# A change to a kernel

A Trainium2 kernel in raw Bass. Each change is traced through the code before it is run; then its result is given, and at the end why.

## The inputs

The reference program's inputs, by name, type and shape:

~~~text
x: float32 [6250, 256]
src: int32 [200000]
dst: int32 [200000]
L0_gnn_W: float32 [512, 256]
L0_gnn_b: float32 [256]
L0_mix_Wqkv: float32 [256, 768]
L0_mix_Wout: float32 [256, 256]
L0_mix_gamma: float32 [256]
L0_ffn_router_w: float32 [8, 256]
L0_ffn_w1: float32 [8, 256, 256]
L0_ffn_b1: float32 [8, 256]
L0_ffn_w2: float32 [8, 256, 256]
L0_ffn_b2: float32 [8, 256]
~~~

## The kernel

This version passes the check below. Parts that the changes do not touch are left out, as marked.

~~~python
from collections import namedtuple
from contextlib import ExitStack
import concourse.bass as bass
from concourse import mybir
F32 = mybir.dt.float32
F16 = mybir.dt.float16
I32 = mybir.dt.int32
U32 = mybir.dt.uint32
ALU = mybir.AluOpType
ACT = mybir.ActivationFunctionType
AX = mybir.AxisListType
P = 128
NODES = 6250
EDGES = 200000
D = 256
KC = D // P
HEADS = 8
DH = D // HEADS
EXPERTS = 8
LN_EPS = 1e-5
NORM_FLOOR = 1e-12
SCALE = DH ** -0.5
RSQRT_MAGIC = 0x5F3759DF
RSQRT_UNSCALE = -1.0 / 8192
BLOCKS = -(-NODES // P)
LAST_ROWS = NODES - (BLOCKS - 1) * P
NODES_PAD = BLOCKS * P
EDGES_PER_NODE = EDGES // NODES
TILES = BLOCKS * P * EDGES_PER_NODE // P
EDGE_TILES = -(-EDGES // P)
TILE_NODES = P // EDGES_PER_NODE
SETS = 12
GROUP_TILES, GROUP_SPAN = 2, 11
SET_GROUPS = P // GROUP_SPAN
SET_TILES = SET_GROUPS * GROUP_TILES
SET_ROWS = SET_GROUPS * GROUP_SPAN
DENSE_TILES = SETS * SET_TILES
GROUPS_IN_ALL = SETS * SET_GROUPS
KEYS = BLOCKS * GROUP_SPAN
KEY_COLS = KEYS + KEYS % 2
HALF_HI = (range(0, BLOCKS // 2), range(BLOCKS // 2, BLOCKS))
HALF_KEYS = [slice(h.start * GROUP_SPAN, h.stop * GROUP_SPAN) for h in HALF_HI]
BUILD_BUFS = 3
DOH_RING = 8
DOH_BATCH = 4
MULT_CHUNK = 7
GATHER_TILES = EDGE_TILES - DENSE_TILES
ZONE_TILES = 16
ZONES = -(-GATHER_TILES // ZONE_TILES)
ZONE_NODES = ZONE_TILES * TILE_NODES
ZONE_BACK = (P - ZONE_NODES) // 2
SET_NODES = SET_TILES * TILE_NODES
SET_BACK = (P - SET_NODES) // 2
FAR_ZONES = TILES // ZONE_TILES
SUM_COLS = NODES_PAD + P
CHUNK = 7
CHUNKS = BLOCKS // CHUNK
GROUP_CHUNKS = (range(0, 1), range(1, 3), range(3, 5), range(5, 7))
GROUPS = len(GROUP_CHUNKS)
GROUP_MOST = 2 * CHUNK
PIECES = (range(0, 7), range(7, 21), range(21, 35), range(35, 42), range(42, 49))
PIECES_OF = ((0,), (1,), (2,), (3, 4))
RING = 24
OH_RING = 16
OH_BATCH = 4
GATHERS_PER_WAIT = 8
LEAD = 8
HI_ON_VECTOR = 3
FULL_TILES, LAST_EDGES = divmod(EDGES, P)
REACH, GROUP_REACH = (P - 1) / 2, (GROUP_SPAN - 1) / 2
KV_BUFS = 4
LAG = 2
assert BLOCKS == CHUNK * CHUNKS and DENSE_TILES % DOH_BATCH == 0 and DENSE_TILES % DOH_RING == 0
C_EYE = P
C_IOTA = 384
C_MASK = 512
C_COLS = 640
WEIGHT_LOADS = 10
Q_LINKS, SPLIT_LINKS = 3, 1
HEAD_LINKS = 32
ROUTE_LINKS, PICK_LINKS = 9, 7
B1_TILES, B2_TILES = 4, 3
B1_DENSE, B2_DENSE = 2.1, 2.7
BUILD_COST, HI_COST, FINISH_COST = 0.46, 0.23, 0.6
HEAD0_TILES = (4, 4, 8)
MAIN_RATE = 2.6
EARLY_EXPERTS = 6
# ... lines 88 to 91 left out
def zone_start(z):
    return TILE_NODES * (DENSE_TILES + z * ZONE_TILES) - ZONE_BACK
def set_start(s):
    return s * SET_NODES - SET_BACK
def sum_col(node):
    return node + ZONE_BACK
def zone_ends(tiles):
    return [j // ZONE_TILES for j in tiles if j % ZONE_TILES == ZONE_TILES - 1 or j == GATHER_TILES - 1]
def dense_pieces():
    pieces = []
    for s in range(SETS):
        for g in range(SET_GROUPS):
            pieces.append((BUILD_COST, Build(s, g)))
            if g == 2 and s:
                pieces.append((FINISH_COST, Finish(s - 1)))
        for h in range(0, BLOCKS, MULT_CHUNK):
            pieces.append((HI_COST * MULT_CHUNK, Mult(s, range(h, h + MULT_CHUNK))))
    return pieces + [(FINISH_COST, Finish(SETS - 1))]
def plan_b():
    units, pieces, given, spent, tile = [], dense_pieces(), 0.0, 0.0, 0
    for kind, tiles, budget in (("b1", B1_TILES, B1_DENSE), ("b2", B2_TILES, B2_DENSE)):
        for k in range(BLOCKS):
            given += budget
            now = []
            while pieces and spent < given:
                spent += pieces[0][0]
                now.append(pieces.pop(0)[1])
            half = len(now) // 2
            units.append(Unit(kind, k, range(tile, tile + tiles), now[:half], now[half:]))
            tile += tiles
    assert not pieces
    return units, tile
UNITS, B_TILES = plan_b()
B1_UNITS, B2_UNITS = UNITS[:BLOCKS], UNITS[BLOCKS:]
HEAD0_PARTS = [range(B_TILES + sum(HEAD0_TILES[:n]), B_TILES + sum(HEAD0_TILES[:n + 1])) for n in range(3)]
MAIN_TILE = HEAD0_PARTS[-1].stop
MAIN_ZONE = -(-B_TILES // ZONE_TILES) if B_TILES % ZONE_TILES else B_TILES // ZONE_TILES
def main_steps():
    count = [0, 0] + [min(GATHER_TILES - MAIN_TILE, int(MAIN_RATE * k)) for k in range(BLOCKS * EXPERTS - LAG + 1)]
    return [(*divmod(k, EXPERTS), range(MAIN_TILE + count[k], MAIN_TILE + count[k + 1]))
            for k in range(BLOCKS * EXPERTS)]
STEPS = main_steps()
assert STEPS[-1][2].stop == GATHER_TILES
def dense_uses(pieces):
    return [("set", p.set) for p in pieces if isinstance(p, Finish)]
def use_order():
    order = ["base", "place", "flag"]
    for u in B1_UNITS:
        order += [("xn", u.block), *dense_uses(u.before), *dense_uses(u.after)]
        order += [("zone", z) for z in zone_ends(u.tiles)]
    order += ["k_col", "k_row"]
    for u in B2_UNITS:
        order += [*dense_uses(u.before), *dense_uses(u.after)] + [("zone", z) for z in zone_ends(u.tiles)]
    order += [("zone", z) for z in zone_ends(HEAD0_PARTS[0])] + [("q", 0), "context"]
    order += [("zone", z) for part in HEAD0_PARTS[1:] for z in zone_ends(part)] + [("tokens", 0)]
    for m, e, tiles in STEPS:
        if e == 0:
            order.append(("logits", m))
        if e == 1 and m + 1 < BLOCKS:
            order.append(("q", m + 1))
        if e == 2:
            order.append(("combine", m))
        if e == 3:
            order.append(("bias", m))
        order += [("zone", z) for z in zone_ends(tiles)]
        if e == EXPERTS - 1 and m + 1 < BLOCKS:
            order.append(("tokens", m + 1))
    return order
USE = {name: n for n, name in enumerate(use_order())}
HALF_OF = {(s, g, h): (s * SET_GROUPS + g) * 2 + h for s in range(SETS) for g in range(SET_GROUPS) for h in (0, 1)}
def windows_of(b):
    zones = [z for z in range(ZONES) if -P < zone_start(z) - b * P < P]
    sets = [s for s in range(SETS) if -P < set_start(s) - b * P < P]
    return sets, zones
def stand_alone(engine, passed):
    engine.sem_inc(passed, 1)
def gps_kernel(nc, x, src, dst, gnn_w, gnn_b, wqkv, wout, gamma, router_wt, w1, b1t, w2, b2, consts, out):
    with ExitStack() as ctx:
        def sb(name, cols, dt=F32, rows=P):
            return ctx.enter_context(nc.sbuf_tensor("sb_" + name, [rows, cols], dt))
        def bank(name):
            return ctx.enter_context(nc.psum_tensor("ps_" + name, [P, 512], F32))
        def sem(name):
            return ctx.enter_context(nc.semaphore(name))
        table = nc.dram_tensor("xn_table", [NODES_PAD, 2 * D], F16, kind="Internal").ap()
        xnt_dram = nc.dram_tensor("xn_transposed", [BLOCKS * P, D], F32, kind="Internal").ap()
        kv_dram = nc.dram_tensor("keys_values", [NODES_PAD, 2 * D], F32, kind="Internal").ap()
# ... lines 179 to 250 left out
        WE = EXPERTS * KC * D
        w1_sb = arena[:, 0:WE].rearrange("p (e k h) -> p e k h", e=EXPERTS, k=KC)
        w2_sb = arena[:, WE:2 * WE].rearrange("p (e k h) -> p e k h", e=EXPERTS, k=KC)
        def buf(tensor, n, first=0):
            return tensor[:, first + n * D:first + (n + 1) * D]
        def halves(ap):
            return ap.rearrange("p (k c) -> p k c", k=KC)
        def by_head(ap):
            return ap.rearrange("p (h c) -> p h c", h=HEADS)
# ... lines 260 to 287 left out
        PLACE_SLOT = RING - 6
# ... lines 289 to 325 left out
        tile_i = small_i[:, 0:GROUP_MOST]
        top_i = small_i[:, 8:16].bitcast(U32)
        top_ib = small_i[:, 16:24].bitcast(U32)
        const_landed, dst_landed, idx_landed = sem("const_landed"), sem("dst_landed"), sem("idx_landed")
        x_landed = [sem(f"x_landed{c}") for c in range(CHUNKS)]
        weights_landed = sem("weights_landed")
        experts_landed = [sem(f"expert_landed{e}") for e in range(EXPERTS)]
        passed = sem("passed")
        base_made, sums_cleared = sem("base_made"), sem("sums_cleared")
        cleared = sem("cleared")
        place_row_made = sem("place_row_made")
        stats_made = sem("stats_made")
        stat_chain, rstd_made = sem("stat_chain"), sem("rstd_made")
        xn_made, hi_made, lo_made = sem("xn_made"), sem("hi_made"), sem("lo_made")
        rows_stored = sem("rows_stored")
        far_chain, far_reduced, flag_made = sem("far_chain"), sem("far_reduced"), sem("flag_made")
        edge_chain, dist_made, rel_made = sem("edge_chain"), sem("dist_made"), sem("rel_made")
        landed = [sem(f"gather_landed{r}") for r in range(RING)]
        tiles_used = sem("tiles_used")
        onehot_made = sem("onehot_made")
        dense_onehots = sem("dense_onehots")
        half_built, half_evicted = sem("half_built"), sem("half_evicted")
        set_summed, set_copied, set_added = sem("set_summed"), sem("set_copied"), sem("set_added")
        placed = sem("placed")
        zone_copied = sem("zone_copied")
        zone_added = sem("zone_added")
        turn_filled, turn_read = sem("turn_filled"), sem("turn_read")
        pre_idx, pre_landed = sem("pre_idx"), sem("pre_landed")
        pre_chain, pre_onehots, pre_summed = sem("pre_chain"), sem("pre_onehots"), sem("pre_summed")
        pre_copied, pre_turned, pre_added = sem("pre_copied"), sem("pre_turned"), sem("pre_added")
        xb_landed = [sem("xb_landed0"), sem("xb_landed1")]
        xn_copied = sem("xn_copied")
        kv_filled = sem("kv_filled")
        kv_copied = sem("kv_copied")
        xnt_stored = [sem("xnt_stored0"), sem("xnt_stored1")]
        kv_stored = [sem("kv_stored0"), sem("kv_stored1")]
        k_maxed = sem("k_maxed")
# ... lines 363 to 380 left out
        def wait(engine, semaphore, value):
            if value > 0:
                engine.wait_ge(semaphore, value)
        def rows_of(b):
            return LAST_ROWS if b == BLOCKS - 1 else P
        def zone_bank(z):
            return zone_sum[0] if z < MAIN_ZONE else zone_sum[(z - MAIN_ZONE + 1) % 2]
        @block.sync
        def _(sp):
# ... lines 390 to 417 left out
            def load_xb(b):
                sp.dma_start(x_b[b % 2], x[b * P:(b + 1) * P, :]).then_inc(xb_landed[b % 2], 16)
# ... lines 420 to 433 left out
            def load_kv(b):
                n, rows = b % KV_BUFS, rows_of(b)
                keys = kv_dram[b * P:b * P + rows, 0:D]
                values = kv_dram[b * P:b * P + rows, D:2 * D].rearrange("p (k c) -> p k c", k=KC)
                sp.dma_start(k_b[n][0:rows], keys).then_inc(k_landed[n], 16)
                sp.dma_start(v_b[n][0:rows, :, 0:P], values).then_inc(k_landed[n], 16)
            def load_block(b):
                sp.dma_start(xnt[b % 2], xnt_dram[b * P:(b + 1) * P, :]).then_inc(xnt_landed[b % 2], 16)
                sp.dma_start(x_in[b % 2], x[b * P:(b + 1) * P, :]).then_inc(xin_landed[b % 2], 16)
            last_finish = max(u.block for u in B2_UNITS if Finish(SETS - 1) in u.before + u.after)
            def load_expert(e):
                sp.dma_start(w1_sb[:, e, :, :], w1[e].rearrange("(k p) h -> p k h", p=P)).then_inc(experts_landed[e], 16)
                sp.dma_start(w2_sb[:, e, :, :], w2[e].rearrange("(k p) h -> p k h", p=P)).then_inc(experts_landed[e], 16)
# ... lines 447 to 472 left out
        def _(pool):
            ends = P * SET_TILES
            pool.iota(rel_wide[:, 0:DENSE_TILES].bitcast(I32), [[SET_NODES, SETS], [0, SET_TILES]],
                      base=set_start(0), channel_multiplier=0)
            full = (TILES - DENSE_TILES) // ZONE_TILES
            done = DENSE_TILES + full * ZONE_TILES
            pool.iota(rel_wide[:, DENSE_TILES:done].bitcast(I32), [[ZONE_NODES, full], [0, ZONE_TILES]],
                      base=zone_start(0), channel_multiplier=0)
            if done < TILES:
                pool.iota(rel_wide[:, done:TILES].bitcast(I32), [[0, TILES - done]], base=zone_start(full),
                          channel_multiplier=0)
            pool.iota(key_number.bitcast(I32), [[1, KEY_COLS]], base=0, channel_multiplier=0).then_inc(base_made, 1)
            pool.iota(row_number.bitcast(I32), [[1, GROUP_SPAN]], base=0, channel_multiplier=0).then_inc(place_row_made, 1)
            pool.wait_ge(place_row_made, 1)
            pool.tensor_copy(row_float, row_number.bitcast(I32)).then_inc(place_row_made, 1)
            pool.wait_ge(place_row_made, 2)
            pool.wait_ge(far_chain, 1)
            pool.tensor_tensor(
                place_row.rearrange("p (g c) -> p g c", c=GROUP_SPAN),
                rel_wide[0:1, 0:DENSE_TILES:GROUP_TILES].unsqueeze(2).to_broadcast([1, GROUPS_IN_ALL, GROUP_SPAN]),
                row_float.unsqueeze(1).to_broadcast([1, GROUPS_IN_ALL, GROUP_SPAN]),
                ALU.add).then_inc(place_row_made, 1)
            pool.wait_ge(idx_landed, 16)
            pool.wait_ge(cleared, 1)
            pool.wait_ge(rows_stored, 16 * len(PIECES))
            def gather(tile_idx, place, signal):
                pool.indirect_dma_start(ring3[:, place, 0:2 * D], None, table,
                                        bass.IndirectOffsetOnAxis(tile_idx, 0)).then_inc(signal, 16)
            pool.wait_ge(flag_made, 1)
            some_far = pool.value_load(flag[0:1, 0:1], min_val=0, max_val=P * NODES_PAD)
            with pool.If(some_far > 0):
                with pool.Fori(0, FAR_ZONES) as z:
                    pool.wait_ge(pre_summed, z * BLOCKS + 1)
                    pool.tensor_copy(idx_now[:, :],
                                     idx[:, bass.ds(z * ZONE_TILES, ZONE_TILES)]).then_inc(pre_idx, 1)
                    pool.wait_ge(pre_idx, z + 1)
                    stand_alone(pool, passed)
                    for j in range(ZONE_TILES):
                        gather(idx_now[:, j:j + 1], j, pre_landed)
                pool.wait_ge(pre_summed, FAR_ZONES * BLOCKS + 1)
            for j in range(GATHER_TILES):
                if j % GATHERS_PER_WAIT == 0:
                    pool.wait_ge(tiles_used, j + GATHERS_PER_WAIT)
                    stand_alone(pool, passed)
                if j == PLACE_SLOT:
                    pool.wait_ge(cleared, 2)
                gather(idx[:, DENSE_TILES + j:DENSE_TILES + j + 1], j % RING, landed[j % RING])
        @block.tensor
        def _(pe):
            pe.sem_inc(tiles_used, RING)
            pe.sem_inc(expert_filled, len(act_h))
            pe.sem_inc(pre_summed, 1)
            def sum_tiles(tiles):
                for j in tiles:
                    z, place = divmod(j, ZONE_TILES)
                    first, last = place == 0, j in (z * ZONE_TILES + ZONE_TILES - 1, GATHER_TILES - 1)
                    oh, rows = onehot3[:, j % OH_RING, :], ring3[:, j % RING, :]
                    if first:
                        if z == MAIN_ZONE:
                            pe.wait_ge(set_copied, SETS)
                        wait(pe, zone_copied, z if z < MAIN_ZONE else z - 1)
                    pe.wait_ge(landed[j % RING], (j // RING + 1) * 16)
                    pe.wait_ge(onehot_made, j // OH_BATCH + 1)
                    pe.matmul(zone_bank(z)[:, 0:D], oh, rows[:, 0:D], start=first, stop=False, skip_group_check=True)
                    pe.matmul(zone_bank(z)[:, 0:D + 1], oh, rows[:, D:2 * D + 1], start=False, stop=last,
                              skip_group_check=True).then_inc(tiles_used, 1)
            def turn(use, ins):
                pe.wait_ge(turn_read, USE[use])
                for k in range(KC):
                    t = pe.transpose(turned[:, k * P:(k + 1) * P], ins[:, k * P:(k + 1) * P], eye)
                return t
            def turn_zones(tiles):
                for z in zone_ends(tiles):
                    pe.wait_ge(zone_copied, z + 1)
                    turn(("zone", z), zone_sb[z % 2]).then_inc(turn_filled, 1)
            def dense(pieces):
                for p in pieces:
                    if isinstance(p, Build):
                        build_group(p.set * SET_GROUPS + p.group)
                    elif isinstance(p, Mult):
                        multiply(p.set, p.chunk)
                    else:
                        place_set(p.set)
            def build_group(g):
                pe.wait_ge(dense_onehots, g * GROUP_TILES // DOH_BATCH + 1)
                for h in (0, 1):
                    q = g * 2 + h
                    wait(pe, half_evicted, q - BUILD_BUFS + 1)
                    keys = HALF_KEYS[h]
                    for n in range(GROUP_TILES):
                        place = (g * GROUP_TILES + n) % DOH_RING
                        mm = pe.matmul(build[q % BUILD_BUFS][:, 0:keys.stop - keys.start], lo_onehot3[:, place, :],
                                       key_onehot3[:, place, keys], start=n == 0, stop=n == GROUP_TILES - 1,
                                       skip_group_check=True)
                    mm.then_inc(half_built, 1)
            def multiply(s, chunk):
                first_half = chunk.stop <= HALF_HI[0].stop
                pe.wait_ge(half_evicted, (s + 1) * SET_GROUPS * 2 - first_half)
                wait(pe, set_copied, s)
                for h in chunk:
                    pe.matmul(set_sum[0:SET_ROWS, 0:D], adj3[:, h, :], rows16[:, h, 0:D], start=h == 0, stop=False,
                              skip_group_check=True)
                    mm = pe.matmul(set_sum[0:SET_ROWS, 0:D + 1], adj3[:, h, :], rows16[:, h, D:2 * D + 1],
                                   start=False, stop=h == BLOCKS - 1, skip_group_check=True)
                if chunk.stop == BLOCKS:
                    mm.then_inc(set_summed, 1)
            def place_set(s):
                pe.wait_ge(set_copied, s + 1)
                pe.wait_ge(placed, s + 1)
                pe.wait_ge(turn_read, USE["set", s])
                to = place_onehot[s % 2][0:SET_ROWS, :]
                for k in range(KC):
                    pe.matmul(turned[:, k * P:(k + 1) * P], set_sb[0:SET_ROWS, k * P:(k + 1) * P], to,
                              start=True, stop=True, skip_group_check=True)
                pe.matmul(turned[:, D:D + 1], to, set_sb[0:SET_ROWS, D:D + 1], start=True, stop=True,
                          skip_group_check=True).then_inc(turn_filled, 1)
            pe.wait_ge(far_chain, 1)
            pe.matmul(turned[:, 0:GROUPS_IN_ALL], ones[0:1, :], rel_wide[0:1, 0:DENSE_TILES:GROUP_TILES],
                      start=True, stop=True, skip_group_check=True).then_inc(turn_filled, 1)
            pe.wait_ge(place_row_made, 3)
            pe.wait_ge(turn_read, USE["place"])
            for s in range(SETS):
                mm = pe.matmul(turned[0:SET_ROWS, 2 * P + s:2 * P + s + 1],
                               place_row[:, s * SET_ROWS:(s + 1) * SET_ROWS], ones[0:1, 0:1],
                               start=True, stop=True, skip_group_check=True)
            mm.then_inc(turn_filled, 1)
            pe.wait_ge(far_reduced, 1)
            pe.wait_ge(turn_read, USE["flag"])
            pe.matmul(turned[0:1, 0:1], far_max, ones[:, 0:1], start=True, stop=True).then_inc(turn_filled, 1)
            pe.wait_ge(flag_made, 1)
            some_far = pe.value_load(flag[0:1, 0:1], min_val=0, max_val=P * NODES_PAD)
            with pe.If(some_far > 0):
                with pe.Fori(0, FAR_ZONES) as z:
                    pe.wait_ge(pre_landed, (z + 1) * (16 * ZONE_TILES))
                    stand_alone(pe, passed)
                    with pe.Fori(0, BLOCKS) as w:
                        n = z * BLOCKS + w
                        pe.wait_ge(pre_onehots, n + 1)
                        for j in range(ZONE_TILES):
# ... lines 612 to 614 left out
                            mm = pe.matmul(zone_sum[0][:, 0:D + 1], oh, rows[:, D:2 * D + 1], start=False,
                                           stop=j == ZONE_TILES - 1, skip_group_check=True)
                        mm.then_inc(pre_summed, 1)
                        pe.wait_ge(pre_copied, n + 1)
                        pe.wait_ge(pre_added, n + 1)
# ... lines 620 to 624 left out
            def keys_values(b):
                pe.wait_ge(turn_read, USE["xn", b] + 1)
                wait(pe, kv_copied, b - 1)
                for c in range(KC):
                    mm = pe.matmul(kv_bank[b % 2][:, :], halves(xnt_b[b % 2])[:, c, :], w_kv3[:, c, :],
                                   start=c == 0, stop=c == KC - 1)
                mm.then_inc(kv_filled, 1)
            for u in B1_UNITS:
                pe.wait_ge(xn_copied, u.block + 1)
# ... lines 634 to 646 left out
            def add_context(b):
                n, rows = b % KV_BUFS, rows_of(b)
                pe.wait_ge(k_exped, b + 1)
                for c in range(KC):
                    mm = pe.matmul(context[c], k_b[n][0:rows, c * P:(c + 1) * P], v_b[n][0:rows, c, :],
                                   start=False, stop=b == BLOCKS - 1, skip_group_check=True)
                mm.then_inc(context_summed, 1)
            for u in B2_UNITS:
                dense(u.before)
# ... lines 656 to 659 left out
            def project(b):
                pe.wait_ge(xnt_landed[b % 2], b // 2 * 16 + 16)
                wait(pe, proj_read, 2 * b)
                for c in range(KC):
                    mm = pe.matmul(proj[:, :], halves(xnt[b % 2])[:, c, :], w_aq3[:, c, :],
                                   start=c == 0, stop=c == KC - 1)
                mm.then_inc(proj_filled, 1)
            def turn_q(b):
                pe.wait_ge(q_ready, b + 1)
# ... lines 669 to 676 left out
                for n, (start, degrees) in enumerate(parts):
                    move = start - b * P
                    mm = pe.matmul(turned[:, D:D + 1], shifted16[:, P - move:2 * P - move], degrees,
                                   start=n == 0, stop=n == len(parts) - 1, skip_group_check=True)
                mm.then_inc(turn_filled, 1)
            def mix(b):
                pe.wait_ge(turn_read, USE["q", b] + 1)
                pe.wait_ge(proj_read, 2 * b + 1)
                for c in range(KC):
                    pe.matmul(proj[:, 0:D], sums3[:, c, sum_col(b * P):sum_col(b * P) + P], w_nb3[:, c, :],
                              start=c == 0, stop=c == KC - 1, skip_group_check=True)
                for c in range(KC):
                    mm = pe.matmul(proj[:, D:2 * D], halves(q_turned[:, 0:D])[:, c, :], w_mix3[:, c, :],
                                   start=c == 0, stop=c == KC - 1, skip_group_check=True)
                mm.then_inc(proj_filled, 1)
            def turn_tokens(b):
                pe.wait_ge(tokens_ready, b + 1)
                turn(("tokens", b), tokens).then_inc(turn_filled, 1)
            def route(b):
                pe.wait_ge(turn_read, USE["logits", b])
                for c in range(KC):
                    mm = pe.matmul(turned[:, 0:EXPERTS], halves(tokens_t[b % 2])[:, c, :], router3[:, c, :],
                                   start=c == 0, stop=c == KC - 1, skip_group_check=True)
                mm.then_inc(turn_filled, 1)
            def turn_combine(b):
                pe.wait_ge(turn_read, USE["combine", b])
                pe.wait_ge(combine_made, b + 1)
                pe.transpose(turned[0:EXPERTS, 0:P], combine[b % 2], eye).then_inc(turn_filled, 1)
            def add_b2(b):
                pe.wait_ge(turn_read, USE["bias", b])
                pe.matmul(turned[:, 0:D], combine_t, b2_row[:, :], start=True, stop=True,
                          skip_group_check=True).then_inc(turn_filled, 1)
            def up(b, e):
                wait(pe, hidden_act, b * EXPERTS + e - 1)
                if b == 0:
                    pe.wait_ge(experts_landed[e], 32)
                for j in range(KC):
                    for c in range(KC):
                        mm = pe.matmul(hidden[e % 2][:, j * P:(j + 1) * P],
                                       w1_sb[:, e, c, j * P:(j + 1) * P], halves(tokens_t[b % 2])[:, c, :],
                                       start=c == 0, stop=c == KC - 1, skip_group_check=True)
                mm.then_inc(hidden_filled, 1)
            def down(n):
                e = n % EXPERTS
                pe.wait_ge(hidden_act, n + 1)
                wait(pe, expert_added, n - 1)
                for c in range(KC):
                    mm = pe.matmul(expert[e % 2][:, 0:D], halves(act_h[e % len(act_h)])[:, c, :], w2_sb[:, e, c, :],
                                   start=c == 0, stop=c == KC - 1, skip_group_check=True)
                mm.then_inc(expert_filled, 1)
            project(0)
            sum_tiles(HEAD0_PARTS[0])
# ... lines 729 to 735 left out
            for c in range(KC):
                mm = pe.matmul(proj[:, c * D:(c + 1) * D], halves(ctx_t)[:, c, :], w_out3[:, c, :],
                               start=True, stop=True, skip_group_check=True)
            mm.then_inc(mix_filled, 1)
            turn_zones(HEAD0_PARTS[1])
            pe.wait_ge(mix_ready, 1)
# ... lines 742 to 771 left out
        def _(act):
            def clear_sums(n):
                act.wait_ge(lo_made, n + 1)
                last = n == len(PIECES) - 1
                cols = sums[:, PIECES[n].start * D:KC * SUM_COLS if last else PIECES[n].stop * D]
                act.activation(cols, zeros[:, 0:1].to_broadcast([P, cols.shape[1]]),
                               ACT.Copy).then_inc(sums_cleared, 1)
            for g in range(GROUPS):
                act.wait_ge(rstd_made, g + 1)
                for n in PIECES_OF[g]:
                    for b in PIECES[n]:
                        xb = xn_all[:, b, :]
                        ins = act.activation(xb, xb, ACT.Identity, bias=shift[:, b:b + 1], scale=rstd[:, b:b + 1])
                    ins.then_inc(xn_made, 1)
                    if n < HI_ON_VECTOR:
                        act.wait_ge(xn_made, n + 1)
                        act.activation(rows16[:, PIECES[n].start:PIECES[n].stop, 0:D],
                                       xn_all[:, PIECES[n].start:PIECES[n].stop, :], ACT.Copy).then_inc(hi_made, 1)
            for n in range(len(PIECES)):
                clear_sums(n)
            act.wait_ge(flag_made, 1)
            some_far = act.value_load(flag[0:1, 0:1], min_val=0, max_val=P * NODES_PAD)
            with act.If(some_far > 0):
                with act.Fori(0, FAR_ZONES * BLOCKS) as n:
                    act.wait_ge(pre_summed, n + 2)
                    act.wait_ge(pre_added, n + 1)
                    act.activation(zone_sb[0][:, :], zone_sum[0][:, 0:D + 1], ACT.Copy).then_inc(pre_copied, 1)
                act.wait_ge(pre_added, FAR_ZONES * BLOCKS + 1)
            def copy_zones(tiles):
                for z in zone_ends(tiles):
                    act.wait_ge(tiles_used, min((z + 1) * ZONE_TILES, GATHER_TILES) + RING)
                    wait(act, zone_added, z - 1)
                    act.activation(zone_sb[z % 2][:, :], zone_bank(z)[:, 0:D + 1], ACT.Copy).then_inc(zone_copied, 1)
            def dense(pieces):
                for p in pieces:
                    if isinstance(p, Build):
                        for h in (0, 1):
                            q = (p.set * SET_GROUPS + p.group) * 2 + h
                            act.wait_ge(half_built, q + 1)
                            to = adj3[:, HALF_HI[h].start:HALF_HI[h].stop,
                                      p.group * GROUP_SPAN:(p.group + 1) * GROUP_SPAN]
                            keys = HALF_KEYS[h].stop - HALF_KEYS[h].start
                            act.activation(to, build[q % BUILD_BUFS][:, 0:keys].rearrange(
                                "p (h c) -> p h c", c=GROUP_SPAN), ACT.Copy).then_inc(half_evicted, 1)
                    elif isinstance(p, Mult) and p.chunk.stop == BLOCKS:
                        act.wait_ge(set_summed, p.set + 1)
                        if p.set:
                            act.wait_ge(turn_filled, USE["set", p.set - 1] + 1)
                        act.activation(set_sb[0:SET_ROWS, :], set_sum[0:SET_ROWS, 0:D + 1],
                                       ACT.Copy).then_inc(set_copied, 1)
            def make_xn(b):
                act.wait_ge(xb_landed[b % 2], b // 2 * 16 + 16)
                act.activation(xn_b, x_b[b % 2], ACT.Identity, bias=shift[:, b:b + 1],
                               scale=rstd[:, b:b + 1]).then_inc(xn_copied, 1)
# ... lines 826 to 840 left out
            def exp_keys(b):
                n, rows = b % KV_BUFS, rows_of(b)
                act.wait_ge(k_shifted, b + 1)
                act.activation(k_b[n][0:rows], k_b[n][0:rows], ACT.Exp).then_inc(k_exped, 1)
            exp_keys(0)
            for u in B2_UNITS:
# ... lines 847 to 851 left out
            def exp_q(b):
                act.wait_ge(proj_read, 2 * b + 1)
                act.activation(q_soft, q_soft, ACT.Exp).then_inc(q_exped, 1)
            def copy_q(b):
                act.wait_ge(turn_filled, USE["q", b] + 1)
                act.activation(q_turned, turned[:, 0:D + 1], ACT.Copy).then_inc(turn_read, 1)
            def copy_tokens(b):
                act.wait_ge(turn_filled, USE["tokens", b] + 1)
                act.activation(tokens_t[b % 2], turned[:, 0:D], ACT.Copy).then_inc(turn_read, 1)
            def gelu(b, e):
                act.wait_ge(hidden_filled, b * EXPERTS + e + 1)
                act.wait_ge(expert_filled, b * EXPERTS + e + 1)
                for j in range(KC):
                    ins = act.activation(halves(act_h[e % len(act_h)])[:, j, :], hidden[e % 2][:, j * P:(j + 1) * P],
                                         ACT.Gelu, bias=b1_col[:, e * KC + j:e * KC + j + 1])
                ins.then_inc(hidden_act, 1)
# ... lines 868 to 892 left out
        def _(dve):
            dve.sem_inc(pre_added, 1)
            class Chain:
                def __init__(self, done, before, links=0):
                    self.done, self.before, self.links = done, before, links
                def link(self, ins, meanwhile=None):
                    self.links += 1
                    ins.then_inc(self.done, 1)
                    if meanwhile:
                        next(meanwhile, None)
                    dve.wait_ge(self.done, self.before + self.links)
            def rsqrt(chain, v, y, h, bits, meanwhile=None):
                chain.link(dve.tensor_scalar(bits, v.bitcast(I32), 1, None, ALU.logical_shift_right), meanwhile)
                chain.link(dve.tensor_scalar(y.bitcast(I32), bits, -1.0, float(RSQRT_MAGIC), ALU.mult, ALU.add),
                           meanwhile)
                for _ in range(3):
                    chain.link(dve.tensor_tensor(h, v, y, ALU.mult), meanwhile)
                    chain.link(dve.scalar_tensor_tensor(out=h, in0=h, scalar=-0.5, in1=y, op0=ALU.mult,
                                                        op1=ALU.mult), meanwhile)
                    chain.link(dve.scalar_tensor_tensor(out=y, in0=h, scalar=1.5, in1=y, op0=ALU.add,
                                                        op1=ALU.mult), meanwhile)
# ... lines 914 to 946 left out
            def take_stats(g):
                blocks = [b for c in GROUP_CHUNKS[g] for b in range(c * CHUNK, (c + 1) * CHUNK)]
                for n, b in enumerate(blocks):
                    if b % CHUNK == 0:
                        dve.wait_ge(x_landed[b // CHUNK], 16)
                    ins = dve.bn_stats(stats[g % 2][:, 6 * n:6 * n + 6], xn_all[:, b, :])
                    if b == blocks[-1]:
                        ins.then_inc(stats_made, 1)
                    yield
            def measure_groups():
                by_group = (P, GROUPS_IN_ALL, GROUP_TILES)
                dve.wait_ge(turn_filled, USE["base"] + 1)
                dve.scalar_tensor_tensor(
                    out=group_rel.rearrange("p (g t) -> p g t", t=GROUP_TILES),
                    in0=rel_wide[:, 0:DENSE_TILES].rearrange("p (g t) -> p g t", t=GROUP_TILES), scalar=-GROUP_REACH,
                    in1=turned[:, 0:GROUPS_IN_ALL].unsqueeze(2).to_broadcast(by_group),
                    op0=ALU.add, op1=ALU.subtract).then_inc(turn_read, 1)
                dve.wait_ge(turn_read, USE["base"] + 1)
                dve.scalar_tensor_tensor(out=group_out, in0=group_rel, scalar=-1.0, in1=group_rel, op0=ALU.mult,
                                         op1=ALU.max).then_inc(dist_made, 1)
# ... lines 967 to 987 left out
            def make_lo(n):
                piece = slice(PIECES[n].start, PIECES[n].stop)
                dve.wait_ge(hi_made, n + 1)
                dve.tensor_tensor(rows16[:, piece, D:2 * D], xn_all[:, piece, :], rows16[:, piece, 0:D],
                                  ALU.subtract).then_inc(lo_made, 1)
# ... lines 993 to 1025 left out
            def make_onehot(place, rel_col):
                return dve.tensor_scalar(onehot3[:, place, :], iota16[:, :], rel_col, None, ALU.is_equal)
            some_far = dve.value_load(flag[0:1, 0:1], min_val=0, max_val=P * NODES_PAD)
            with dve.If(some_far > 0):
                dve.wait_ge(sums_cleared, len(PIECES))
                dve.tensor_scalar(dist, dist, REACH, None, ALU.is_gt).then_inc(far_chain, 1)
                dve.wait_ge(far_chain, 2)
# ... lines 1033 to 1055 left out
            dve.tensor_scalar(rel_pairs, rel_wide.unsqueeze(2).to_broadcast([P, TILES, 2]), REACH, None,
                              ALU.add).then_inc(rel_made, 1)
            dve.wait_ge(turn_filled, USE["place"] + 1)
            dve.memset(ring3[:, PLACE_SLOT:RING, 2 * D:2 * D + 1], 1.0).then_inc(cleared, 1)
            dve.tensor_copy(shifted16[:, :], cst[:, 0:3 * P])
            dve.wait_ge(rel_made, 1)
            def compare(to, numbers, pairs, cols):
                tiles = to.shape[1]
                return dve.tensor_tensor(
                    to.rearrange("p t (c two) -> p t c two", two=2),
                    numbers.rearrange("p (c two) -> p c two", two=2).unsqueeze(1).to_broadcast(
                        [P, tiles, cols // 2, 2]),
                    pairs.unsqueeze(2).to_broadcast([P, tiles, cols // 2, 2]), ALU.is_equal)
            def make_onehots(j):
                if j >= GATHER_TILES:
                    return
                tiles = min(OH_BATCH, GATHER_TILES - j)
                place = j % OH_RING
                dve.wait_ge(tiles_used, j + tiles + RING - OH_RING)
                compare(onehot3[:, place:place + tiles, :], iota16[:, :],
                        rel_pairs[:, DENSE_TILES + j:DENSE_TILES + j + tiles, :], P).then_inc(onehot_made, 1)
            def onehots(tiles):
                for j in tiles:
                    if j % OH_BATCH == 0:
                        make_onehots(j + LEAD)
                        yield
            for j in range(0, LEAD, OH_BATCH):
                make_onehots(j)
            dve.wait_ge(idx_landed, 16)
            dve.tensor_scalar(src_hi.bitcast(I32), idx[:, 0:DENSE_TILES], 7, None, ALU.logical_shift_right)
            dve.tensor_scalar(src_lo.bitcast(I32), idx[:, 0:DENSE_TILES], P - 1, None, ALU.bitwise_and)
            dve.tensor_tensor(group_rel, group_out, group_rel, ALU.add).then_inc(edge_chain, 1)
            dve.wait_ge(edge_chain, 2)
            dve.tensor_copy(lo_pairs3, src_lo.bitcast(I32).unsqueeze(2).to_broadcast([P, DENSE_TILES, 2]))
            dve.scalar_tensor_tensor(out=src_hi, in0=src_hi.bitcast(I32), scalar=float(GROUP_SPAN), in1=group_rel,
                                     op0=ALU.mult, op1=ALU.add).then_inc(edge_chain, 1)
            dve.wait_ge(edge_chain, 3)
# ... lines 1093 to 1095 left out
            def make_dense_onehots(n):
                t = n * DOH_BATCH
                if t >= DENSE_TILES:
                    return
                place = t % DOH_RING
                if t >= DOH_RING:
                    dve.wait_ge(half_built, (t + DOH_BATCH - DOH_RING) // GROUP_TILES * 2)
                compare(lo_onehot3[:, place:place + DOH_BATCH, :], iota16[:, :], lo_pairs3[:, t:t + DOH_BATCH, :], P)
                compare(key_onehot3[:, place:place + DOH_BATCH, :], iota_key[:, :],
                        rel_pairs[:, t:t + DOH_BATCH, :], KEY_COLS).then_inc(dense_onehots, 1)
# ... lines 1106 to 1108 left out
            def dense(pieces):
                for p in pieces:
                    if isinstance(p, Build):
                        t = (p.set * SET_GROUPS + p.group + 1) * GROUP_TILES
                        if t % DOH_BATCH == 0:
                            make_dense_onehots(t // DOH_BATCH - 1 + dense_lead)
                    elif isinstance(p, Mult):
                        if p.chunk.start == 0:
                            if p.set >= 2:
                                dve.wait_ge(turn_filled, USE["set", p.set - 2] + 1)
                            dve.tensor_scalar(place_onehot[p.set % 2][0:SET_ROWS, :], iota_w[0:SET_ROWS],
                                              place_col[0:SET_ROWS, p.set:p.set + 1], None,
                                              ALU.is_equal).then_inc(placed, 1)
                    else:
                        add_set(p.set)
            def add_set(s):
                dve.wait_ge(turn_filled, USE["set", s] + 1)
                wait(dve, set_added, s)
                first = sum_col(set_start(s))
                window = sums3[:, :, first:first + P]
                dve.tensor_copy(set_deg[:, s:s + 1], turned[:, D:D + 1])
                dve.tensor_tensor(window, turned3, window, ALU.add).then_inc(set_added, 1)
                dve.wait_ge(set_added, s + 1)
                stand_alone(dve, turn_read)
            def add_zones(tiles):
                for z in zone_ends(tiles):
                    dve.wait_ge(turn_filled, USE["zone", z] + 1)
                    wait(dve, zone_added, z)
                    first = sum_col(zone_start(z))
                    window = sums3[:, :, first:first + P]
                    dve.tensor_tensor(window, turned3, window, ALU.add).then_inc(turn_read, 1)
                    dve.tensor_copy(zone_deg[:, z:z + 1], zone_sb[z % 2][:, D:D + 1]).then_inc(zone_added, 1)
                    dve.wait_ge(turn_read, USE["zone", z] + 1)
            dve.memset(k_max, -3.0e38).then_inc(k_maxed, 1)
            def max_keys(b):
                dve.wait_ge(kv_copied, b + 1)
                dve.wait_ge(k_maxed, b + 1)
                dve.tensor_tensor(k_max, k_max, kv_b[b % 2][:, 0:D], ALU.max).then_inc(k_maxed, 1)
            dve.wait_ge(sums_cleared, len(PIECES))
            for u in B1_UNITS:
                for _ in onehots(u.tiles):
# ... lines 1150 to 1171 left out
            def shift_keys(b):
                n, rows = b % KV_BUFS, rows_of(b)
                dve.wait_ge(k_landed[n], b // KV_BUFS * 32 + 32)
                dve.tensor_tensor(k_b[n][0:rows], k_b[n][0:rows], k_max_row[0:rows],
                                  ALU.subtract).then_inc(k_shifted, 1)
# ... lines 1177 to 1187 left out
            def split_projection(b):
                chain = Chain(q_chain, b * Q_LINKS)
                dve.wait_ge(proj_filled, 2 * b + 1)
                dve.tensor_tensor(self_part, proj[:, 0:D], bias_row[:, :], ALU.add)
                chain.link(dve.tensor_reduce(q_max, by_head(proj[:, D:2 * D]), AX.X, ALU.max))
                dve.tensor_tensor(by_head(q_soft), by_head(proj[:, D:2 * D]),
                                  q_max.unsqueeze(2).to_broadcast([P, HEADS, DH]),
                                  ALU.subtract).then_inc(proj_read, 1)
                assert chain.links == SPLIT_LINKS
            def soften_q(b):
                chain = Chain(q_chain, b * Q_LINKS, SPLIT_LINKS)
                dve.wait_ge(q_exped, b + 1)
                chain.link(dve.tensor_reduce(q_sum, by_head(q_soft), AX.X, ALU.add))
                chain.link(dve.reciprocal(q_sum, q_sum))
                dve.tensor_tensor(by_head(q_soft), by_head(q_soft),
                                  q_sum.unsqueeze(2).to_broadcast([P, HEADS, DH]), ALU.mult).then_inc(q_ready, 1)
            def invert_degrees(b, meanwhile=None):
                chain = Chain(head_chain, b * HEAD_LINKS)
                dve.wait_ge(turn_read, USE["q", b] + 1)
                chain.link(dve.tensor_tensor(inv_deg, q_turned[:, D:D + 1], far_deg[:, b:b + 1], ALU.add), meanwhile)
                chain.link(dve.tensor_scalar(inv_deg, inv_deg, 1.0, None, ALU.max), meanwhile)
                chain.link(dve.reciprocal(inv_deg, inv_deg), meanwhile)
                return chain
            def take_parts(b, chain, meanwhile=None):
                dve.wait_ge(proj_filled, 2 * b + 2)
                dve.scalar_tensor_tensor(out=g_out, in0=proj[:, 0:D], scalar=inv_deg, in1=self_part,
                                         op0=ALU.mult, op1=ALU.add)
                chain.link(dve.bn_stats(st6, proj[:, D:2 * D]), meanwhile)
                stand_alone(dve, passed)
                chain.link(dve.bn_aggr(mv, st6), meanwhile)
                dve.scalar_tensor_tensor(out=mixed, in0=proj[:, D:2 * D], scalar=mv[:, 0:1], in1=gamma_row[:, :],
                                         op0=ALU.subtract, op1=ALU.mult).then_inc(proj_read, 1)
            def find_norms(b, chain, meanwhile=None):
                chain.link(dve.tensor_scalar(g_out, g_out, 0.0, None, ALU.max), meanwhile)
                chain.link(dve.tensor_tensor_reduce(g_square, g_out, g_out, 1.0, 0.0, ALU.mult, ALU.add,
                                                    sq_var[:, 0:1]), meanwhile)
                chain.link(dve.tensor_scalar(sq_var[:, 1:2], mv[:, 1:2], LN_EPS, None, ALU.add), meanwhile)
                rsqrt_scaled(chain, sq_var, inv_norms, h2, small_i[:, 24:26], meanwhile)
                dve.tensor_scalar(inv_norms[:, 1:2], inv_norms[:, 1:2], RSQRT_UNSCALE, None, ALU.mult)
                chain.link(dve.tensor_scalar(inv_norms[:, 0:1], inv_norms[:, 0:1], RSQRT_UNSCALE, 1.0 / NORM_FLOOR,
                                             ALU.mult, ALU.min), meanwhile)
            def join_parts(b, chain, meanwhile=None):
                dve.wait_ge(xin_landed[b % 2], b // 2 * 16 + 16)
                chain.link(dve.scalar_tensor_tensor(out=partly, in0=g_out, scalar=inv_norms[:, 0:1],
                                                    in1=x_in[b % 2], op0=ALU.mult, op1=ALU.add), meanwhile)
                chain.link(dve.scalar_tensor_tensor(out=x_mid, in0=mixed, scalar=inv_norms[:, 1:2], in1=partly,
                                                    op0=ALU.mult, op1=ALU.add), meanwhile)
                chain.link(dve.bn_stats(st6b, x_mid), meanwhile)
                stand_alone(dve, passed)
                chain.link(dve.bn_aggr(mvb, st6b), meanwhile)
                chain.link(dve.tensor_scalar(var_b, mvb[:, 1:2], LN_EPS, None, ALU.add), meanwhile)
            def make_tokens(b, chain, meanwhile=None):
                rsqrt_scaled(chain, var_b, inv_b, h_b, small_i[:, 26:27], meanwhile)
                chain.link(dve.tensor_scalar(inv_b, inv_b, RSQRT_UNSCALE, None, ALU.mult), meanwhile)
                dve.tensor_scalar(tokens, x_mid, mvb[:, 0:1], inv_b, ALU.subtract, ALU.mult).then_inc(tokens_ready, 1)
            def start_output(b, chain):
                dve.wait_ge(tokens_ready, b + 1)
                wait(dve, out_stored[b % 2], b // 2 * 16)
                chain.link(dve.tensor_tensor(out_sb[b % 2], x_mid, tokens, ALU.add))
                assert chain.links == HEAD_LINKS
# ... lines 1248 to 1265 left out
            def weigh(b):
                chain = Chain(route_chain, b * ROUTE_LINKS, PICK_LINKS)
                dve.wait_ge(tanh_made, b + 1)
                dve.tensor_scalar(route1, tanh_gap, 0.5, 0.5, ALU.mult, ALU.add)
                chain.link(dve.tensor_scalar(route2, tanh_gap, -0.5, 0.5, ALU.mult, ALU.add))
                chain.link(dve.tensor_scalar(comb_part, pick1, route1, None, ALU.mult))
                dve.scalar_tensor_tensor(out=combine[b % 2], in0=pick2, scalar=route2, in1=comb_part,
                                         op0=ALU.mult, op1=ALU.add).then_inc(combine_made, 1)
                assert chain.links == ROUTE_LINKS
                dve.wait_ge(combine_made, b + 1)
            def add_expert(n):
                b, e = divmod(n, EXPERTS)
                dve.wait_ge(expert_filled, n + len(act_h) + 1)
                wait(dve, expert_added, n)
                dve.scalar_tensor_tensor(out=out_sb[b % 2], in0=expert[e % 2][:, 0:D],
                                         scalar=combine[b % 2][:, e:e + 1], in1=out_sb[b % 2],
                                         op0=ALU.mult, op1=ALU.add).then_inc(expert_added, 1)
            def add_bias(b):
                dve.wait_ge(turn_filled, USE["bias", b] + 1)
                dve.wait_ge(expert_added, b * EXPERTS + 1)
                dve.tensor_tensor(out_sb[b % 2], turned[:, 0:D], out_sb[b % 2], ALU.add).then_inc(turn_read, 1)
                dve.wait_ge(turn_read, USE["bias", b] + 1)
# ... lines 1288 to 1356 left out
def constants():
    import numpy as np
    c = np.zeros((P, C_COLS), np.float32)
    c[np.arange(P), C_EYE + np.arange(P)] = 1.0
    c[:, C_IOTA:C_IOTA + P] = np.arange(P)
    c[:, C_MASK:C_MASK + P] = np.kron(np.eye(P // DH), np.ones((DH, DH)))
    return c
def kernel(x, src, dst, L0_gnn_W, L0_gnn_b, L0_mix_Wqkv, L0_mix_Wout, L0_mix_gamma, L0_ffn_router_w,
# ... lines 1365 to 1371 left out
    def by_tile(edges, filler):
        filled = np.concatenate([edges, np.full(spare, filler, edges.dtype)])
        return np.ascontiguousarray(filled.reshape(TILES, P).T)
# ... lines 1375 to 1391 left out
    args = [nc.dram_tensor(name, a.shape, mybir.dt.from_np(a.dtype), kind="ExternalInput").ap()
            for name, a in arrays.items()]
    out = nc.dram_tensor("out", (NODES, D), F32, kind="ExternalOutput").ap()
# ... lines 1395 to 1398 left out
~~~

## The check

Each version is built for the chip and then run in the instruction-level simulator with its race detector on. The run must end, and the outputs must be finite and agree with the reference within bounds. A version can fail by a data race, a semaphore race, a deadlock, NaN or inf, wrong values, a read of memory that it has not written, or a refusal by the build. The simulator fills memory that was never written with NaN and refuses most reads of bytes that still belong to an earlier tile. The race detector takes semaphore waits and drains, with what follows from them, as order. Queue order serves between TensorE's matmuls and transposes, except in the row-tile case below; on another engine it does not order a compute instruction's write after an earlier compute instruction's read, whatever the distance. It also counts as data races, when nothing orders them, two engines on one PSUM bank and 32-partition quadrant, reads included; two matmuls from different row tiles of one tiling mode into one bank and quadrant; and two Pool instructions in which different Q7 cores both read or both write the same 16 partitions, the cores being counted from each operand's start partition. A wait on an engine's compute instruction covers its earlier compute instructions. Most reads of SBUF or PSUM bytes last written under another tensor's name are refused, padding included.

## Change 1, to the kernel above

~~~diff
--- before.py
+++ after.py
@@ -132,6 +132,11 @@
             for k in range(BLOCKS * EXPERTS)]
 STEPS = main_steps()
 assert STEPS[-1][2].stop == GATHER_TILES
+TILE_GROUPS = [t for t in [u.tiles for u in UNITS] + HEAD0_PARTS + [tiles for _, _, tiles in STEPS] if len(t)]
+GROUP_OF_TILE = [n for n, t in enumerate(TILE_GROUPS) for _ in t]
+assert [j for t in TILE_GROUPS for j in t] == list(range(GATHER_TILES))
+def groups_through(tile):
+    return GROUP_OF_TILE[tile] + 1
 def dense_uses(pieces):
     return [("set", p.set) for p in pieces if isinstance(p, Finish)]
 def use_order():
@@ -341,7 +346,7 @@
         far_chain, far_reduced, flag_made = sem("far_chain"), sem("far_reduced"), sem("flag_made")
         edge_chain, dist_made, rel_made = sem("edge_chain"), sem("dist_made"), sem("rel_made")
         landed = [sem(f"gather_landed{r}") for r in range(RING)]
-        tiles_used = sem("tiles_used")
+        groups_used = sem("groups_used")
         onehot_made = sem("onehot_made")
         dense_onehots = sem("dense_onehots")
         half_built, half_evicted = sem("half_built"), sem("half_evicted")
@@ -511,15 +516,14 @@
                         gather(idx_now[:, j:j + 1], j, pre_landed)
                 pool.wait_ge(pre_summed, FAR_ZONES * BLOCKS + 1)
             for j in range(GATHER_TILES):
-                if j % GATHERS_PER_WAIT == 0:
-                    pool.wait_ge(tiles_used, j + GATHERS_PER_WAIT)
+                if j % GATHERS_PER_WAIT == 0 and j >= RING:
+                    pool.wait_ge(groups_used, groups_through(j + GATHERS_PER_WAIT - 1 - RING))
                     stand_alone(pool, passed)
                 if j == PLACE_SLOT:
                     pool.wait_ge(cleared, 2)
                 gather(idx[:, DENSE_TILES + j:DENSE_TILES + j + 1], j % RING, landed[j % RING])
         @block.tensor
         def _(pe):
-            pe.sem_inc(tiles_used, RING)
             pe.sem_inc(expert_filled, len(act_h))
             pe.sem_inc(pre_summed, 1)
             def sum_tiles(tiles):
@@ -534,8 +538,10 @@
                     pe.wait_ge(landed[j % RING], (j // RING + 1) * 16)
                     pe.wait_ge(onehot_made, j // OH_BATCH + 1)
                     pe.matmul(zone_bank(z)[:, 0:D], oh, rows[:, 0:D], start=first, stop=False, skip_group_check=True)
-                    pe.matmul(zone_bank(z)[:, 0:D + 1], oh, rows[:, D:2 * D + 1], start=False, stop=last,
-                              skip_group_check=True).then_inc(tiles_used, 1)
+                    mm = pe.matmul(zone_bank(z)[:, 0:D + 1], oh, rows[:, D:2 * D + 1], start=False, stop=last,
+                                   skip_group_check=True)
+                if len(tiles):
+                    mm.then_inc(groups_used, 1)
             def turn(use, ins):
                 pe.wait_ge(turn_read, USE[use])
                 for k in range(KC):
@@ -799,7 +805,7 @@
                 act.wait_ge(pre_added, FAR_ZONES * BLOCKS + 1)
             def copy_zones(tiles):
                 for z in zone_ends(tiles):
-                    act.wait_ge(tiles_used, min((z + 1) * ZONE_TILES, GATHER_TILES) + RING)
+                    act.wait_ge(groups_used, groups_through(min((z + 1) * ZONE_TILES, GATHER_TILES) - 1))
                     wait(act, zone_added, z - 1)
                     act.activation(zone_sb[z % 2][:, :], zone_bank(z)[:, 0:D + 1], ACT.Copy).then_inc(zone_copied, 1)
             def dense(pieces):
@@ -1071,7 +1077,8 @@
                     return
                 tiles = min(OH_BATCH, GATHER_TILES - j)
                 place = j % OH_RING
-                dve.wait_ge(tiles_used, j + tiles + RING - OH_RING)
+                if j + tiles > OH_RING:
+                    dve.wait_ge(groups_used, groups_through(j + tiles - OH_RING - 1))
                 compare(onehot3[:, place:place + tiles, :], iota16[:, :],
                         rel_pairs[:, DENSE_TILES + j:DENSE_TILES + j + tiles, :], P).then_inc(onehot_made, 1)
             def onehots(tiles):
~~~

### Trace

1. Hunks in order.
 - Module level: `TILE_GROUPS` (non-empty tile ranges of units, head parts and steps), `GROUP_OF_TILE`, an assert, and `groups_through(tile)`.
 - Semaphore `tiles_used` is replaced by `groups_used`.
 - Pool: the gather wait on ring slots becomes a wait on `groups_used`, only for `j >= RING`; the first three waits and their `stand_alone` go.
 - PE: `pe.sem_inc(tiles_used, RING)` goes; `sum_tiles` increments once per call, on the last matmul, instead of once per tile.
 - ACT: `copy_zones` waits on `groups_used` before reading the zone's PSUM bank.
 - DVE: `make_onehots` waits on `groups_used` before overwriting `onehot3` slots, only when `j + tiles > OH_RING`.

2. Constants. `BLOCKS` = 49, `TILES` = 1568, `EDGE_TILES` = 1563, `DENSE_TILES` = 12*22 = 264, `GATHER_TILES` = 1299, `ZONES` = 82. B1 gives 49 groups of 4: tiles 0..195. B2 gives 49 groups of 3: tiles 196..342, so `B_TILES` = 343 and `MAIN_ZONE` = 22. Head parts are 343..346, 347..350, 351..358. Main tiles are 359..1298, 940 of them. The count list starts 0, 0, 0, 2, so steps 0 and 1 are empty; `int(2.6*k)` reaches 940 at k = 362, so late steps are empty too. `if len(t)` drops them from the list and `if len(tiles)` drops them from the increments. The ranges are contiguous, so the assert holds and group numbering agrees with one increment per non-empty call.

3. Does the PE increment cover the earlier tiles? The increment rides on the last matmul of the group. The Trainium skill's TensorE page states that MATMULs start and complete in program order, so a value of n+1 means all matmuls of groups 0..n are done. There is one incrementing engine and no clear, so no wait can be met by a foreign increment.

4. Pool, can ring slots be reused too soon? The old wait at j = 24 was `tiles_used` >= 32, that is 8 tiles past the initial 24. The new wait is `groups_through(24 + 7 - 24)` = group of tile 7 = index 1, value 2: tiles 0..7 done. A middle trip, j = 224: group of tile 207, start 205, index 49 + 3 = 52, value 53: tiles through 207. Last trip, j = 1296: the argument is 1279, inside the table. For j = 0, 8, 16 the old wait was for at most 24, met by the initial increment alone, so it ordered nothing against a matmul. Slot reuse stays covered.

5. Can the Pool wait be for a group that needs a gather not yet issued? The argument is j - 17 and the longest group has 8 tiles, so the group ends no later than j - 10. Every gather below j is already issued. That wait cannot close a cycle by itself.

6. DVE, `onehot3` reuse. For j = 12, `j + tiles` = 16, not above 16: no earlier user of slots 12..15, and the old wait of 24 was also met at the start. For j = 16: `groups_through(3)` = 1, tiles 0..3 done, the users of slots 0..3. In general the wait names tile j - 13, whose group ends at j - 6 at most, and one-hots through j - 1 were made by earlier calls. With `LEAD` = 8 a call made at tile t waits for tile t - 5; in B2, t = s + 2 of a unit starting at s reaches tile s - 3, the previous unit's whole group. That group needs no one-hot from this call, so this wait adds no direct cycle.

7. ACT, `copy_zones`. Zone z is copied after `groups_through` of its last tile. For zone 0 the last tile is 15, in group 12..15, index 3, value 4; the next zone begins with tile 16 in group 16..19. PE at tile 16 has `first` true and waits `zone_copied` >= 1. ACT needs value 4, which PE gave at the end of group 3. This closes. All B1 groups are 4 long and 16 is a multiple of 4, so every boundary up to 192 falls between groups.

8. Does a B2 group ever straddle a zone boundary? Groups start at 196 + 3n. Boundary 208: 208 - 196 = 12, a multiple of 3, so group 205..207 ends exactly there. Boundary 224: 224 - 196 = 28 = 9*3 + 1, so the group with n = 9 is 223, 224, 225. Tile 223 is the last of zone 13 and tile 224 the first of zone 14, in one `sum_tiles` call.

9. Following that call. For tile 223, `last` is true and its matmuls issue; there is no increment now. For tile 224, `divmod(224, 16)` = (14, 0), `first` is true, 14 < 22, so `wait(pe, zone_copied, z if z < MAIN_ZONE else z - 1)` waits `zone_copied` >= 14. That is the copy of zone 13, since copies count 1 for zone 0. ACT's copy of zone 13 first waits `groups_used` >= `groups_through(min(14 * 16, 1299) - 1)` = `groups_through(223)`. The group index is 49 + 9 = 58, so the value is 59. Before this call PE has finished groups 0..57, value 58. The 59th increment is on tile 225's matmul, after the wait at tile 224.

10. Can another line break this cycle? `groups_used` is incremented only in `sum_tiles`; the initial `sem_inc` of `RING` is gone and the new count has no slack. `zone_copied` is incremented by the `copy_zones` line for each zone in order. In the old code tile 223's own matmul raised `tiles_used` to 224 + 24 = 248, exactly what ACT waited for, so ACT could copy while PE stood at tile 224. PE now waits for ACT and ACT for PE. The B2 loop lines on PE and ACT are left out in part, but the unit's range is the `u.tiles` that the group table is built from.

11. Remaining places. Boundary 240 (44 = 14*3 + 2) splits group 238..240 likewise, and 272 (76 = 25*3 + 1) splits 271..273. In the main part z > `MAIN_ZONE` waits only for zone z - 2, two banks alternating, so a straddle there does not close a cycle; at z = 22 it waits for 21 copies, zone 20, whose last tile 335 is in an earlier group. Nothing before tile 224 looks unordered: the far branch keeps its own semaphores.

12. Weighing. Slot reuse on the ring and on `onehot3` is covered, and no semaphore race appears. The cycle at tile 224 depends on fixed tile numbers and not on timing, so it is met on every schedule. The forecast is that PE and ACT stop for good in the tenth B2 unit, with the other engines piling up behind them.

Verdict before the run: it deadlocks (chance of passing: 3 in 100).

### Result

The version deadlocked.

~~~text
DeadlockException: Deadlock detected!
simulate(): machine quiescent with 5 timeline(s) still parked — deadlock:
  Core 0: PE waits for ACT, ACT waits for PE.
  The program has branches, so an instruction said to be still to come may never run.
  Core 0: PE is stuck at I-8169 (EventSemaphore, just before kernel.py:540): zone_copied (Sem170) is 13 and must be >= 14. ACT I-19760 (Activation, kernel.py:810) would add 1, but comes 1 instruction after I-19759, where ACT is stuck; 68 more instructions would add to it.
  Core 0: ACT is stuck at I-19759 (EventSemaphore, just before kernel.py:810): groups_used (Sem161) is 58 and must be >= 59. PE I-8175 (Matmult, kernel.py:541) would add 1, but comes 5 instructions after I-8169, where PE is stuck; 404 more instructions would add to it.
  Core 0: DVE is stuck at I-23223 (EventSemaphore, just before kernel.py:1146): turn_filled (Sem172) is 74 and must be >= 75. PE I-8198 (Matmult, kernel.py:548) would add 1, but comes 25 instructions after I-8169, where PE is stuck; 319 more instructions would add to it.
  Core 0: SP is stuck at I-415 (DMACopy, kernel.py:443): context_summed (Sem199) is 9 and must be >= 10. PE I-8178 (Matmult, kernel.py:657) would add 1, but comes 7 instructions after I-8169, where PE is stuck; 39 more instructions would add to it.
  Core 0: PL is stuck at I-1755 (EventSemaphore, just before kernel.py:504): groups_used (Sem161) is 58 and must be >= 59. PE I-8175 (Matmult, kernel.py:541) would add 1, but comes 5 instructions after I-8169, where PE is stuck; 404 more instructions would add to it.
~~~

## Trying a fix

Step 9 found it: PE holds `zone_copied` at 13 of 14, ACT `groups_used` at 58 of 59. `sum_tiles` must also count at a zone's last tile, and `GROUP_OF_TILE` must split there. One rule mends 224, 240, 272 and every later straddle.

~~~diff
--- before.py
+++ after.py
@@ -134,5 +134,6 @@
 assert STEPS[-1][2].stop == GATHER_TILES
 TILE_GROUPS = [t for t in [u.tiles for u in UNITS] + HEAD0_PARTS + [tiles for _, _, tiles in STEPS] if len(t)]
-GROUP_OF_TILE = [n for n, t in enumerate(TILE_GROUPS) for _ in t]
+GROUP_ENDS = {t[-1] for t in TILE_GROUPS} | set(range(ZONE_TILES - 1, GATHER_TILES, ZONE_TILES))
+GROUP_OF_TILE = [sum(end < j for end in GROUP_ENDS) for j in range(GATHER_TILES)]
 assert [j for t in TILE_GROUPS for j in t] == list(range(GATHER_TILES))
 def groups_through(tile):
@@ -541,6 +542,6 @@
                     mm = pe.matmul(zone_bank(z)[:, 0:D + 1], oh, rows[:, D:2 * D + 1], start=False, stop=last,
                                    skip_group_check=True)
-                if len(tiles):
-                    mm.then_inc(groups_used, 1)
+                    if last or j == tiles[-1]:
+                        mm.then_inc(groups_used, 1)
             def turn(use, ins):
                 pe.wait_ge(turn_read, USE[use])
~~~

Tile 223 now raises `groups_used` to 59 before PE waits at tile 224, so ACT can copy zone 13. The risk is a mismatch between increments and table; both place an end at the same call ends and zone ends, and a tile that is both counts once. Every group stays inside one `sum_tiles` call and still reaches at least the tile that the old wait named. A second fault hidden in the left-out lines is the remaining doubt. Chance of passing: 93 in 100.

The patched version passed the check.

The run confirms that raising `groups_used` at each zone's last tile as well removes the cycle and that table and increments agree; the patched version was not run on a chip. The patch cures the fault. It gives up only part of the merging: a call that straddles a zone boundary raises the count twice. Both hunks number the same groups and were tested together. No printed line shows another place to mend.

## Why change 1 failed

The deciding rule is that an increment must not sit behind a wait of its own engine whose release depends on it. It follows from the code and the message. In the passing kernel each tile's own matmul raised `tiles_used`, so the increments that ACT needed for a zone all sat on matmuls ahead of PE's wait at the next zone's first tile. A chip would hang as well (not run), because the Trainium skill's hang page names unsatisfiable semaphore waits as a cause.

The trace in hindsight. Steps 8 and 9 decided it, and both hold: the group that straddles the boundary, and the increment placed behind the wait. `context_summed` at 9 agrees with the tenth unit. Step 10 leaned on partly omitted B2 loop lines, and the message confirms both waits. Pool's stop fits step 4's rule at j = 240, which asks for tile 223; it follows from the cycle. Step 11's later straddles are not reached in the failing run. The patched version splits those groups too, and its pass agrees with the slot-reuse findings of steps 4 and 6.

To carry over. When per-tile semaphore increments are merged into one per group, check for each wait the producer itself makes inside a group whether releasing it needs that group's increment, especially where groups of 3 tiles cross zones of 16.
